# A change to a kernel

A Trainium2 kernel in raw Bass. Each change is traced through the code before it is run; then its result is given, and at the end why.

## The inputs

From the reference program:

~~~python
kernel_name = 'mk_gnn_preln_d2_gnn_r8_118a41'
~~~

The reference program's inputs, by name, type and shape:

~~~text
x: float32 [12500, 128]
src: int32 [200000]
dst: int32 [200000]
edge_attr_50: float32 [200000, 50]
L0_gnn_W_rel: float32 [128, 128]
L0_gnn_W_root: float32 [128, 128]
L0_gnn_b_rel: float32 [128]
L1_gnn_We1: float32 [50, 128]
L1_gnn_be1: float32 [128]
L1_gnn_We2: float32 [128, 128]
L1_gnn_be2: float32 [128]
L1_gnn_Wn1: float32 [128, 128]
L1_gnn_bn1: float32 [128]
L1_gnn_Wn2: float32 [128, 128]
L1_gnn_bn2: float32 [128]
~~~

## The kernel

This version passes the check below.

~~~python
from contextlib import ExitStack
import concourse.bass as bass
from concourse import mybir
F32 = mybir.dt.float32
I32 = mybir.dt.int32
ALU = mybir.AluOpType
ACT = mybir.ActivationFunctionType
AX = mybir.AxisListType
P = 128
N_NODES = 12500
N_EDGES = 200000
D = 128
D_EDGE = 50
EPS = 1e-5
TB = 4
BLOCK = TB * P
N_BLOCKS = -(-N_EDGES // BLOCK)
U = 17
ITERS = N_BLOCKS // U
assert ITERS * U == N_BLOCKS
GROUPS = -(-N_NODES // BLOCK)
N_PAD = GROUPS * BLOCK
BLOCKS_PAD = 512
BASE_MAX = N_PAD - P
HALF = 9
EF_BLOCKS = 3
EF_GROUPS = -(-U // EF_BLOCKS)
assert EF_GROUPS % 2 == 0
LATE = GROUPS - (ITERS - 1)
LATE_STEPS = -(-GROUPS // LATE)
assert LATE > 0 and BASE_MAX > N_NODES and LATE * LATE_STEPS - GROUPS < LATE
def build(nc, x, src_cols, dst_cols, dst_blocks, ef_blocks, w_rel_t, w_root_t, b_rel, we1, be1, we2, be2,
          wn1, bn1, wn2, bn2, out):
    h1_rows = nc.dram_tensor("h1_rows", (N_PAD, D), F32, kind="Internal").ap()
    y_rows = nc.dram_tensor("y_rows", (N_PAD, D), F32, kind="Internal").ap()
    lo_dram = nc.dram_tensor("lo_dram", (P, BLOCKS_PAD // P), I32, kind="Internal").ap()
    hi_dram = nc.dram_tensor("hi_dram", (P, BLOCKS_PAD // P), I32, kind="Internal").ap()
    def node_group(rows, g):
        return rows.rearrange("(g t p) f -> g p t f", t=TB, p=P)[bass.ds(g, 1)].rearrange("g p t f -> p (g t) f")
    with ExitStack() as ctx:
        def sb(name, shape, dt=F32):
            return ctx.enter_context(nc.sbuf_tensor(name, shape, dt))
        def bank(name):
            return ctx.enter_context(nc.psum_tensor(name, [P, TB * P], F32))
        def sem(name):
            return ctx.enter_context(nc.semaphore(name))
        agg = [sb("agg0", [P, N_PAD]), sb("agg1", [P, N_PAD])]
        rows = sb("rows", [P, U, TB, D])
        onehot = sb("onehot", [P, 2, TB, P])
        idx = sb("idx", [P, U * TB], I32)
        dst_sb = sb("dst_sb", [P, N_BLOCKS, TB], I32)
        dst_rel = sb("dst_rel", [P, N_BLOCKS, TB])
        blk_sb = agg[1][:, 0:BLOCKS_PAD // P * BLOCK].bitcast(I32).rearrange("p (c e) -> p c e", e=BLOCK)
        lo_sb = sb("lo_sb", [P, BLOCKS_PAD // P], I32)
        hi_sb = sb("hi_sb", [P, BLOCKS_PAD // P], I32)
        base_all = sb("base_all", [P, BLOCKS_PAD], I32)
        hi_row = sb("hi_row", [1, BLOCKS_PAD], I32)
        base_row = sb("base_row", [1, BLOCKS_PAD], I32)
        diff_row = sb("diff_row", [1, BLOCKS_PAD], I32)
        due_row = sb("due_row", [1, N_BLOCKS], I32)
        span = sb("span", [1, 2], I32)
        plan = sb("plan", [1, 2], I32)
        iota_i = sb("iota_i", [P, P], I32)
        part_i = sb("part_i", [P, 1], I32)
        iota_f = sb("iota_f", [P, P])
        part_f = sb("part_f", [P, 1])
        ident = sb("ident", [P, P])
        eps = sb("eps", [P, 1])
        w_rel_sb, w_root_sb = sb("w_rel_sb", [D, D]), sb("w_root_sb", [D, D])
        we1_sb, we2_sb = sb("we1_sb", [D_EDGE, D]), sb("we2_sb", [D, D])
        wn1_sb, wn2_sb = sb("wn1_sb", [D, D]), sb("wn2_sb", [D, D])
        be1_col, bn1_col = sb("be1_col", [D, 1]), sb("bn1_col", [D, 1])
        b_rel_all, be2_all, bn2_all = sb("b_rel_all", [P, D]), sb("be2_all", [P, D]), sb("bn2_all", [P, D])
        e_stats, e_mv = sb("e_stats", [P, U, TB, 6]), sb("e_mv", [P, U, TB, 2])
        e_std, e_rstd, e_shift = sb("e_std", [P, U, TB]), sb("e_rstd", [P, U, TB]), sb("e_shift", [P, U, TB])
        n_stats, n_mv = sb("n_stats", [P, LATE, TB, 6]), sb("n_mv", [P, LATE, TB, 2])
        n_std, n_rstd = sb("n_std", [P, LATE, TB]), sb("n_rstd", [P, LATE, TB])
        n_shift = sb("n_shift", [P, LATE, TB])
        xs, ys = sb("xs", [P, LATE, TB, D]), sb("ys", [P, LATE, TB, D])
        def node_sets(name, k):
            return [sb(name, [P, TB, D])[:, :, :]] + [rows[:, (LATE - 1) * k + r, :, :] for r in range(LATE - 1)]
        def flat(sets):
            return [s.rearrange("p t f -> p (t f)") for s in sets]
        hs, h1s = node_sets("hs", 0), node_sets("h1s", 1)
        hT, aggT = flat(node_sets("hT", 2)), flat(node_sets("aggT", 3))
        ef = [sb("ef_a", [D_EDGE, EF_BLOCKS, BLOCK]), sb("ef_b", [D_EDGE, EF_BLOCKS, BLOCK])]
        hidden = sb("hidden", [P, 2, BLOCK])
        iota_ps = bank("iota_ps")
        seg = [bank("seg_a"), bank("seg_b")]
        hid_ps, ew_ps = bank("hid_ps"), bank("ew_ps")
        node_t, node_o = [bank("node_t"), hid_ps, ew_ps], [bank("node_o"), *seg]
        assert LATE <= 3
        s_idx_a, s_idx_b = sem("s_idx_a"), sem("s_idx_b")
        s_dst, s_blk, s_lo_out, s_hi_out = sem("s_dst"), sem("s_blk"), sem("s_lo_out"), sem("s_hi_out")
        s_lohi, s_lohi_back = sem("s_lohi"), sem("s_lohi_back")
        s_wts = sem("s_wts")
        s_iota, s_const, s_setup, s_plan = sem("s_iota"), sem("s_const"), sem("s_setup"), sem("s_plan")
        s_ident, s_pass = sem("s_ident"), sem("s_pass")
        s_rows = [[sem(f"s_rows{l}_{u}") for u in range(U)] for l in range(2)]
        s_seg = [sem("s_seg_done0"), sem("s_seg_done1")]
        s_acc = [sem("s_acc_done0"), sem("s_acc_done1")]
        s_onehot = [sem("s_onehot0"), sem("s_onehot1")]
        s_bn, s_recip, s_add = sem("s_bn"), sem("s_recip"), sem("s_add")
        s_stats, s_std, s_shift, s_h = sem("s_stats"), sem("s_std"), sem("s_shift"), sem("s_h")
        s_ef = [sem("s_ef_a"), sem("s_ef_b")]
        s_hid, s_silu, s_ew, s_msg = sem("s_hid_done"), sem("s_silu"), sem("s_ew_done"), sem("s_msg")
        s_nx, s_nh, s_nhT, s_nT, s_nbias = sem("s_nx"), sem("s_nh"), sem("s_nhT"), sem("s_nT"), sem("s_nbias")
        s_nx1 = sem("s_nx1")
        s_nbn, s_nstats = [sem("s_nbn0"), sem("s_nbn1")], [sem("s_nstats0"), sem("s_nstats1")]
        s_nstd, s_nrecip = [sem("s_nstd0"), sem("s_nstd1")], [sem("s_nrecip0"), sem("s_nrecip1")]
        s_nshift = [sem("s_nshift0"), sem("s_nshift1")]
        s_no, s_nh1, s_ny, s_h1_out, s_y_out = sem("s_no"), sem("s_nh1"), sem("s_ny"), sem("s_h1_out"), sem("s_y_out")
        s_my, s_mhid, s_msilu, s_mo, s_mbias = sem("s_my"), sem("s_mhid"), sem("s_msilu"), sem("s_mo"), sem("s_mbias")
        s_mout, s_out = sem("s_mout"), sem("s_out")
        block = ctx.enter_context(nc.Block())
        N_WTS = 11
        def done(i, u):
            return i * U + (U + u + 1)
        def slot_free(i, u, slots):
            if u >= slots:
                return done(i, u - slots)
            return done(i, max(v for v in range(U) if v % slots == u % slots) - U)
        def hold(eng, s, value):
            eng.wait_ge(s, value)
            eng.nop(nofuse=True)
        def load_plan(eng):
            eng.wait_ge(s_plan, 1)
            passes = eng.value_load(plan[0:1, 0:1], min_val=1, max_val=-(-N_PAD // P) + 1)
            n_late = eng.value_load(plan[0:1, 1:2], min_val=1, max_val=LATE_STEPS)
            return passes, n_late
        def loop_group(it):
            return (it + (GROUPS - 1)) % GROUPS
        def late_groups(j):
            return [(j * LATE + (GROUPS - LATE + r)) % GROUPS for r in range(LATE)]
        def side_by_side(updates):
            for u in sorted(updates[0]):
                for steps in updates:
                    steps[u]()
        def updates(passes, n_late):
            return passes * ITERS + n_late * LATE
        @block.sync
        def _(sp):
            def load_idx(it, first, last, s):
                sp.dma_start(idx[:, first * TB:last * TB],
                             src_cols[:, bass.ds(it * (U * TB) + first * TB, (last - first) * TB)]).then_inc(s, 16)
            load_idx(0, 0, HALF, s_idx_a)
            load_idx(0, HALF, U, s_idx_b)
            sp.dma_start(blk_sb[:, :, :], dst_blocks.rearrange("p (c e) -> p c e", e=BLOCK)).then_inc(s_blk, 16)
            sp.dma_start(dst_sb[:, :, :], dst_cols.rearrange("p (k t) -> p k t", t=TB)).then_inc(s_dst, 16)
            sp.wait_ge(s_lohi, 2)
            sp.dma_start(lo_dram, lo_sb[:, :]).then_inc(s_lo_out, 16)
            sp.dma_start(hi_dram, hi_sb[:, :]).then_inc(s_hi_out, 16)
            lo_row = lo_dram.rearrange("p c -> (p c)").rearrange("(a k) -> a k", a=1)
            sp.wait_ge(s_lo_out, 16)
            sp.dma_start(base_row[:, :], lo_row).then_inc(s_lohi_back, 16)
            sp.dma_start(base_all[:, :], lo_row.to_broadcast([P, BLOCKS_PAD])).then_inc(s_lohi_back, 16)
            sp.wait_ge(s_hi_out, 16)
            sp.dma_start(hi_row[:, :], hi_dram.rearrange("p c -> (p c)").rearrange("(a k) -> a k", a=1)
                         ).then_inc(s_lohi_back, 16)
            for dst, w in ((w_rel_sb, w_rel_t), (w_root_sb, w_root_t), (we1_sb, we1), (we2_sb, we2),
                           (wn1_sb, wn1), (wn2_sb, wn2), (be1_col, be1), (bn1_col, bn1)):
                sp.dma_start(dst[:, :], w).then_inc(s_wts, 16)
            for dst, b in ((b_rel_all, b_rel), (be2_all, be2), (bn2_all, bn2)):
                sp.dma_start(dst[:, :], b.to_broadcast([P, D])).then_inc(s_wts, 16)
            passes, n_late = load_plan(sp)
            def node_x(groups, n):
                hold(sp, s_ny, n + 1)
                for r, g in enumerate(groups):
                    sp.dma_start(xs[:, r, :, :], node_group(x, g)).then_inc(s_nx, 16)
            with sp.Fori(0, passes) as p:
                with sp.Fori(0, ITERS) as it:
                    i = p * ITERS + it
                    node_x([loop_group(it)], i)
                    for u in range(HALF):
                        hold(sp, s_rows[0][u], i * (16 * TB) + 16 * TB)
                    load_idx(it + 1, 0, HALF, s_idx_a)
                    for u in range(HALF, U):
                        hold(sp, s_rows[0][u], i * (16 * TB) + 16 * TB)
                    load_idx(it + 1, HALF, U, s_idx_b)
            with sp.Fori(0, n_late) as j:
                node_x(late_groups(j), passes * ITERS + j * LATE)
            hold(sp, s_y_out, updates(passes, n_late) * 16)
            def node_y(groups, n):
                hold(sp, s_mout, n + 1)
                for r, g in enumerate(groups):
                    sp.dma_start(ys[:, r, :, :], node_group(y_rows, g)).then_inc(s_my, 16)
            with sp.Fori(0, passes) as p:
                with sp.Fori(0, ITERS) as it:
                    i = p * ITERS + it
                    node_y([loop_group(it)], i)
                    for u in range(HALF):
                        hold(sp, s_rows[1][u], i * (16 * TB) + 16 * TB)
                    load_idx(it + 1, 0, HALF, s_idx_a)
                    for u in range(HALF, U):
                        hold(sp, s_rows[1][u], i * (16 * TB) + 16 * TB)
                    load_idx(it + 1, HALF, U, s_idx_b)
            with sp.Fori(0, n_late) as j:
                node_y(late_groups(j), passes * ITERS + j * LATE)
        @block.gpsimd
        def _(pool):
            nc.gpsimd.iota(iota_i[:, :], pattern=[[1, P]], base=0, channel_multiplier=0)
            nc.gpsimd.iota(part_i[:, :], pattern=[[0, 1]], base=0, channel_multiplier=1)
            nc.gpsimd.iota(due_row[:, :], pattern=[[BLOCK, ITERS], [0, U]], base=0,
                           channel_multiplier=0).then_inc(s_iota, 1)
            passes_so_far = pool.alloc_register("passes_so_far")
            pool.reg_mov(passes_so_far, 1)
            def gather(layer, table, i, loads_before):
                for u in range(U):
                    if u == 0:
                        hold(pool, s_idx_a, (loads_before + i) * 16 + 16)
                    if u == HALF:
                        hold(pool, s_idx_b, (loads_before + i) * 16 + 16)
                    hold(pool, s_seg[layer], slot_free(i, u, U))
                    for t in range(TB):
                        j = u * TB + t
                        pool.indirect_dma_start(
                            out=rows[:, u, t, :], out_offset=None, in_=table,
                            in_offset=bass.IndirectOffsetOnAxis(ap=idx[:, j:j + 1], axis=0),
                        ).then_inc(s_rows[layer][u], 16)
            with pool.Fori(0, passes_so_far) as p:
                with pool.Fori(0, ITERS) as it:
                    gather(0, x, p * ITERS + it, 0)
                hold(pool, s_plan, 1)
                pool.reg_load(passes_so_far, plan[0:1, 0:1])
            passes, n_late = load_plan(pool)
            hold(pool, s_h1_out, updates(passes, n_late) * 16)
            hold(pool, s_ny, updates(passes, n_late) + 1)
            with pool.Fori(0, passes) as p:
                with pool.Fori(0, ITERS) as it:
                    gather(1, h1_rows, p * ITERS + it, passes * ITERS)
        @block.tensor
        def _(pe):
            pe.sem_inc(s_seg[0], U)
            pe.sem_inc(s_seg[1], U)
            pe.sem_inc(s_hid, U)
            pe.sem_inc(s_ew, U)
            passes, n_late = load_plan(pe)
            pe.wait_ge(s_wts, 16 * N_WTS)
            pe.wait_ge(s_ident, 1)
            def segment_sum(layer, i, u):
                pe.wait_ge(s_acc[layer], slot_free(i, u, 2))
                for t in range(TB):
                    mm = pe.matmul(seg[u % 2][:, 0:P], rows[:, u, t, :], onehot[:, u % 2, t, :],
                                   start=(t == 0), stop=(t == TB - 1))
                mm.then_inc(s_seg[layer], 1)
            def node_update0(n, r):
                def transpose():
                    pe.wait_ge(s_nh, n + 1)
                    for t in range(TB):
                        tr = pe.transpose(node_t[r][:, t * P:(t + 1) * P], hs[r][:, t, :], ident[:, :])
                    tr.then_inc(s_nhT, 1)
                def product():
                    pe.wait_ge(s_nT, n + 1)
                    for t in range(TB):
                        o = node_o[r][:, t * D:(t + 1) * D]
                        pe.matmul(o, hT[r][:, t * P:(t + 1) * P], w_root_sb[:, :], start=True, stop=False)
                        mm = pe.matmul(o, aggT[r][:, t * P:(t + 1) * P], w_rel_sb[:, :], start=False, stop=True)
                    mm.then_inc(s_no, 1)
                return {7: transpose, 9: product}
            with pe.Fori(0, passes) as p:
                with pe.Fori(0, ITERS) as it:
                    i = p * ITERS + it
                    steps = node_update0(i, 0)
                    for u in range(U):
                        if u in steps:
                            steps[u]()
                        pe.wait_ge(s_onehot[0], i * U + u + 1)
                        pe.wait_ge(s_h, i * U + u + 1)
                        segment_sum(0, i, u)
            hold(pe, s_acc[0], done(passes * ITERS, -1))
            with pe.Fori(0, n_late) as j:
                side_by_side([node_update0(passes * ITERS + j * LATE + r, r) for r in range(LATE)])
            def edge_hidden(i, u):
                g, k = u // EF_BLOCKS, u % EF_BLOCKS
                if k == 0:
                    pe.wait_ge(s_ef[g % 2], i * (8 * EF_GROUPS) + 16 * (g // 2 + 1))
                pe.matmul(hid_ps[:, :], we1_sb[:, :], ef[g % 2][:, k, :], start=True, stop=True).then_inc(s_hid, 1)
            def edge_weights(i, u):
                pe.wait_ge(s_silu, i * U + u + 1)
                for t in range(TB):
                    mm = pe.matmul(ew_ps[:, t * D:(t + 1) * D], hidden[:, u % 2, t * P:(t + 1) * P], we2_sb[:, :],
                                   start=True, stop=True)
                mm.then_inc(s_ew, 1)
            HIDDEN_AT = 2
            def node_update1(g, n, r, acc_done):
                def hidden_layer():
                    hold(pe, s_acc[1], acc_done)
                    pe.matmul(node_t[r][:, :], wn1_sb[:, :], agg[1][:, bass.ds(g * BLOCK, BLOCK)],
                              start=True, stop=True).then_inc(s_mhid, 1)
                def product():
                    pe.wait_ge(s_msilu, n + 1)
                    for t in range(TB):
                        mm = pe.matmul(node_o[r][:, t * D:(t + 1) * D], hT[r][:, t * P:(t + 1) * P], wn2_sb[:, :],
                                       start=True, stop=True)
                    mm.then_inc(s_mo, 1)
                return {HIDDEN_AT: hidden_layer, 5: product}
            with pe.Fori(0, passes) as p:
                with pe.Fori(0, ITERS) as it:
                    i = p * ITERS + it
                    steps = node_update1(loop_group(it), i, 0, done(i, HIDDEN_AT - 1))
                    edge_hidden(i, 0)
                    for u in range(U):
                        edge_weights(i, u)
                        if u + 1 < U:
                            edge_hidden(i, u + 1)
                        if u in steps:
                            steps[u]()
                        pe.wait_ge(s_msg, i * U + u + 1)
                        segment_sum(1, i, u)
            with pe.Fori(0, n_late) as j:
                side_by_side([node_update1(g, passes * ITERS + j * LATE + r, r, done(passes * ITERS, -1))
                              for r, g in enumerate(late_groups(j))])
        @block.scalar
        def _(act):
            passes, n_late = load_plan(act)
            act.wait_ge(s_const, 1)
            act.wait_ge(s_wts, 16 * N_WTS)
            def edge_std(i, u):
                act.wait_ge(s_stats, i * U + u + 1)
                nc.scalar.activation(e_std[:, u, :], e_mv[:, u, :, 1], ACT.Sqrt, bias=eps[:, :]).then_inc(s_std, 1)
            def edge_relu(i, u):
                act.wait_ge(s_shift, i * U + u + 1)
                for t in range(TB):
                    op = nc.scalar.activation(rows[:, u, t, :], rows[:, u, t, :], ACT.Relu,
                                              bias=e_shift[:, u, t:t + 1], scale=e_rstd[:, u, t:t + 1])
                op.then_inc(s_h, 1)
            def node_std(n, r, ln):
                act.wait_ge(s_nstats[ln], n + 1)
                nc.scalar.activation(n_std[:, r, :], n_mv[:, r, :, 1], ACT.Sqrt, bias=eps[:, :]).then_inc(s_nstd[ln], 1)
            def node_relu(dst, n, r, ln):
                act.wait_ge(s_nshift[ln], n + 1)
                for t in range(TB):
                    op = nc.scalar.activation(dst[:, t, :], xs[:, r, t, :], ACT.Relu,
                                              bias=n_shift[:, r, t:t + 1], scale=n_rstd[:, r, t:t + 1])
                op.then_inc((s_nh, s_nh1)[ln], 1)
            TURN_AT = 8
            def node_update0(g, n, r, acc_done, issued):
                def turned():
                    act.wait_ge(s_nhT, n + 1)
                    nc.scalar.activation(hT[r], node_t[r][:, :], ACT.Copy)
                    act.wait_ge(s_acc[0], acc_done)
                    nc.scalar.activation(aggT[r], agg[0][:, bass.ds(g * BLOCK, BLOCK)],
                                         ACT.Copy).then_inc(s_nT, 1)
                def h1():
                    node_relu(h1s[r], n, r, 1)
                    act.wait_ge(s_nh1, n + 1)
                    act.dma_start(node_group(h1_rows, g), h1s[r]).then_inc(s_h1_out, 16)
                def y():
                    act.wait_ge(s_ny, n + 2)
                    act.dma_start(node_group(y_rows, g), ys[:, r, :, :]).then_inc(s_y_out, 16)
                def stored():
                    act.wait_ge(s_h1_out, issued * 16)
                    act.wait_ge(s_y_out, issued * 16)
                return {4: lambda: node_std(n, r, 0), 6: lambda: node_relu(hs[r], n, r, 0), TURN_AT: turned,
                        11: lambda: node_std(n, r, 1), 13: h1, 15: y, 16: stored}
            with act.Fori(0, passes) as p:
                with act.Fori(0, ITERS) as it:
                    i = p * ITERS + it
                    steps = node_update0(loop_group(it), i, 0, done(i, TURN_AT - 1), i + 1)
                    edge_std(i, 0)
                    for u in range(U):
                        if u in steps:
                            steps[u]()
                        edge_relu(i, u)
                        if u + 1 < U:
                            edge_std(i, u + 1)
            hold(act, s_seg[0], done(passes * ITERS, -1))
            with act.Fori(0, n_late) as j:
                n = passes * ITERS + j * LATE
                side_by_side([node_update0(g, n + r, r, done(passes * ITERS, -1), n + LATE)
                              for r, g in enumerate(late_groups(j))])
            def node_update1(g, n, r, issued):
                def hidden_layer():
                    act.wait_ge(s_mhid, n + 1)
                    nc.scalar.activation(hT[r], node_t[r][:, :], ACT.Silu, bias=bn1_col[:, :]).then_inc(s_msilu, 1)
                def result():
                    act.wait_ge(s_mout, n + 2)
                    act.dma_start(node_group(out, g), xs[:, r, :, :]).then_inc(s_out, 16)
                def stored():
                    act.wait_ge(s_out, issued * 16)
                return {3: hidden_layer, 9: result, 14: stored}
            def load_ef(it, g):
                first, last = g * EF_BLOCKS, min((g + 1) * EF_BLOCKS, U)
                act.dma_start(ef[g % 2][:, 0:last - first, :],
                              ef_blocks[bass.ds(it * U + first, last - first)].rearrange("k c e -> c k e")
                              ).then_inc(s_ef[g % 2], 16)
            load_ef(0, 0)
            load_ef(0, 1)
            with act.Fori(0, passes) as p:
                with act.Fori(0, ITERS) as it:
                    i = p * ITERS + it
                    steps = node_update1(loop_group(it), i, 0, i + 1)
                    for u in range(U):
                        act.wait_ge(s_hid, done(i, u))
                        act.wait_ge(s_ew, slot_free(i, u, 2))
                        nc.scalar.activation(hidden[:, u % 2, :], hid_ps[:, :], ACT.Silu,
                                             bias=be1_col[:, :]).then_inc(s_silu, 1)
                        g = u // EF_BLOCKS
                        if u == min((g + 1) * EF_BLOCKS, U) - 1:
                            load_ef(it + (g + 2) // EF_GROUPS, (g + 2) % EF_GROUPS)
                        if u in steps:
                            steps[u]()
            for g in range(2):
                hold(act, s_ef[g], passes * (8 * EF_GROUPS * ITERS) + 16)
            with act.Fori(0, n_late) as j:
                n = passes * ITERS + j * LATE
                side_by_side([node_update1(g, n + r, r, n + LATE) for r, g in enumerate(late_groups(j))])
        @block.vector
        def _(dve):
            v = nc.vector
            dve.sem_inc(s_acc[0], U)
            dve.sem_inc(s_acc[1], U)
            dve.sem_inc(s_ny, 1)
            dve.sem_inc(s_mout, 1)
            v.memset(eps[:, :], EPS).then_inc(s_const, 1)
            dve.wait_ge(s_iota, 1)
            v.tensor_copy(iota_ps[:, 0:P], iota_i[:, :])
            v.tensor_copy(iota_f[:, :], iota_i[:, :])
            v.tensor_copy(part_f[:, :], part_i[:, :]).then_inc(s_setup, 1)
            dve.wait_ge(s_setup, 1)
            v.tensor_scalar(ident[:, :], iota_f[:, :], part_f[:, 0:1], None, ALU.is_equal).then_inc(s_ident, 1)
            dve.wait_ge(s_blk, 16)
            v.tensor_reduce(lo_sb[:, :], blk_sb[:, :, :], AX.X, ALU.min).then_inc(s_lohi, 1)
            v.tensor_reduce(hi_sb[:, :], blk_sb[:, :, :], AX.X, ALU.max).then_inc(s_lohi, 1)
            v.memset(agg[0][:, :], 0.0)
            dve.wait_ge(s_lohi_back, 48)
            v.tensor_tensor(diff_row[:, :], hi_row[:, :], base_row[:, :], ALU.subtract).then_inc(s_setup, 1)
            dve.wait_ge(s_setup, 2)
            v.tensor_reduce(span[:, 0:1], diff_row[:, :], AX.X, ALU.max).then_inc(s_setup, 1)
            dve.wait_ge(s_setup, 3)
            v.tensor_tensor(diff_row[:, 0:N_BLOCKS], base_row[:, 0:N_BLOCKS], due_row[:, :],
                            ALU.subtract).then_inc(s_setup, 1)
            v.tensor_scalar(plan[:, 0:1], span[:, 0:1], 7, None, ALU.arith_shift_right).then_inc(s_setup, 1)
            dve.wait_ge(s_setup, 5)
            v.tensor_reduce(span[:, 1:2], diff_row[:, 0:N_BLOCKS], AX.X, ALU.min).then_inc(s_setup, 1)
            dve.wait_ge(s_setup, 6)
            v.tensor_scalar(plan[:, 0:1], plan[:, 0:1], 1.0, None, ALU.add).then_inc(s_setup, 1)
            v.tensor_scalar(span[:, 1:2], span[:, 1:2], 0.0, 1.0 - LATE_STEPS, ALU.is_ge, ALU.mult).then_inc(s_setup, 1)
            dve.wait_ge(s_setup, 8)
            v.tensor_scalar(plan[:, 1:2], span[:, 1:2], float(LATE_STEPS), None, ALU.add).then_inc(s_plan, 1)
            passes, n_late = load_plan(dve)
            dve.wait_ge(s_dst, 16)
            def window_targets():
                return v.tensor_tensor(dst_rel[:, :, :], dst_sb[:, :, :],
                                       base_all[:, 0:N_BLOCKS].unsqueeze(2).to_broadcast([P, N_BLOCKS, TB]),
                                       ALU.subtract)
            def next_pass(n):
                v.tensor_scalar(dst_rel[:, :, :], dst_rel[:, :, :], float(P), None, ALU.subtract)
                v.tensor_scalar(base_row[:, :], base_row[:, :], float(P), float(BASE_MAX), ALU.add,
                                ALU.min).then_inc(s_pass, 1)
                dve.wait_ge(s_pass, n)
            def one_hot(layer, i, it, u):
                dve.wait_ge(s_seg[layer], slot_free(i, u, 2))
                v.tensor_tensor(onehot[:, u % 2, :, :],
                                iota_ps[:, 0:P].unsqueeze(1).to_broadcast([P, TB, P]),
                                dst_rel[:, bass.ds(it * U + u, 1), :].rearrange("p k t -> p (k t)").unsqueeze(2)
                                .to_broadcast([P, TB, P]),
                                ALU.is_equal).then_inc(s_onehot[layer], 1)
            def add_window(layer, i, it, u):
                base = dve.value_load(base_row[0:1, bass.ds(it * U + u, 1)], min_val=0, max_val=BASE_MAX)
                window = agg[layer][:, bass.ds(base, P)]
                dve.wait_ge(s_seg[layer], done(i, u))
                dve.wait_ge(s_acc[layer], done(i, u - 1))
                v.tensor_tensor(window, seg[u % 2][:, 0:P], window, ALU.add).then_inc(s_acc[layer], 1)
            def edge_stats(i, u):
                dve.wait_ge(s_rows[0][u], i * (16 * TB) + 16 * TB)
                for t in range(TB):
                    op = v.bn_stats(e_stats[:, u, t, :], rows[:, u, t, :])
                op.then_inc(s_bn, 1)
                hold(dve, s_bn, i * U + u + 1)
                for t in range(TB):
                    op = v.bn_aggr(e_mv[:, u, t, :], e_stats[:, u, t, :])
                op.then_inc(s_stats, 1)
            def edge_shift(i, u):
                dve.wait_ge(s_std, i * U + u + 1)
                v.reciprocal(e_rstd[:, u, :], e_std[:, u, :]).then_inc(s_recip, 1)
                dve.wait_ge(s_recip, i * U + u + 1)
                v.scalar_tensor_tensor(e_shift[:, u, :], e_mv[:, u, :, 0], -1.0, e_rstd[:, u, :],
                                       ALU.mult, ALU.mult).then_inc(s_shift, 1)
            def node_stats(n, r, ln):
                for t in range(TB):
                    op = v.bn_stats(n_stats[:, r, t, :], xs[:, r, t, :])
                op.then_inc(s_nbn[ln], 1)
                hold(dve, s_nbn[ln], n + 1)
                for t in range(TB):
                    op = v.bn_aggr(n_mv[:, r, t, :], n_stats[:, r, t, :])
                op.then_inc(s_nstats[ln], 1)
            def node_shift(n, r, ln):
                dve.wait_ge(s_nstd[ln], n + 1)
                v.reciprocal(n_rstd[:, r, :], n_std[:, r, :]).then_inc(s_nrecip[ln], 1)
                dve.wait_ge(s_nrecip[ln], n + 1)
                v.scalar_tensor_tensor(n_shift[:, r, :], n_mv[:, r, :, 0], -1.0, n_rstd[:, r, :],
                                       ALU.mult, ALU.mult).then_inc(s_nshift[ln], 1)
            def node_update0(n, r, loaded):
                def stats_x():
                    dve.wait_ge(s_nx, loaded * 16)
                    node_stats(n, r, 0)
                def x1():
                    dve.wait_ge(s_no, n + 1)
                    o = node_o[r][:, :].rearrange("p (t f) -> p t f", t=TB)
                    v.tensor_tensor(o, o, b_rel_all[:, :].unsqueeze(1).to_broadcast([P, TB, D]),
                                    ALU.add).then_inc(s_nbias, 1)
                    dve.wait_ge(s_nbias, n + 1)
                    v.tensor_tensor(xs[:, r, :, :], o, xs[:, r, :, :], ALU.add).then_inc(s_nx1, 1)
                    dve.wait_ge(s_nx1, n + 1)
                    node_stats(n, r, 1)
                def y():
                    dve.wait_ge(s_nh1, n + 1)
                    v.tensor_tensor(ys[:, r, :, :], xs[:, r, :, :], h1s[r], ALU.add).then_inc(s_ny, 1)
                return {2: stats_x, 4: lambda: node_shift(n, r, 0), 9: x1, 11: lambda: node_shift(n, r, 1), 13: y}
            window_targets().then_inc(s_setup, 1)
            dve.wait_ge(s_setup, 9)
            with dve.Fori(0, passes) as p:
                with dve.Fori(0, ITERS) as it:
                    i = p * ITERS + it
                    steps = node_update0(i, 0, i + 1)
                    edge_stats(i, 0)
                    edge_stats(i, 1)
                    edge_shift(i, 0)
                    for u in range(U):
                        one_hot(0, i, it, u)
                        if u + 2 < U:
                            edge_stats(i, u + 2)
                        if u + 1 < U:
                            edge_shift(i, u + 1)
                        add_window(0, i, it, u)
                        if u in steps:
                            steps[u]()
                next_pass(p + 1)
            with dve.Fori(0, n_late) as j:
                n = passes * ITERS + j * LATE
                side_by_side([node_update0(n + r, r, n + LATE) for r in range(LATE)])
            v.memset(agg[1][:, :], 0.0)
            window_targets()
            v.tensor_copy(base_row[:, :], base_all[0:1, :]).then_inc(s_setup, 1)
            dve.wait_ge(s_setup, 10)
            def message(i, u):
                dve.wait_ge(s_ew, done(i, u))
                ew = ew_ps[:, :].rearrange("p (t f) -> p t f", t=TB)
                v.tensor_tensor(ew, ew, be2_all[:, :].unsqueeze(1).to_broadcast([P, TB, D]),
                                ALU.add).then_inc(s_add, 1)
                dve.wait_ge(s_add, i * U + u + 1)
                dve.wait_ge(s_rows[1][u], i * (16 * TB) + 16 * TB)
                v.tensor_tensor(rows[:, u, :, :], ew, rows[:, u, :, :], ALU.mult).then_inc(s_msg, 1)
            def node_update1(n, r, loaded):
                def result():
                    dve.wait_ge(s_mo, n + 1)
                    o = node_o[r][:, :].rearrange("p (t f) -> p t f", t=TB)
                    v.tensor_tensor(o, o, bn2_all[:, :].unsqueeze(1).to_broadcast([P, TB, D]),
                                    ALU.add).then_inc(s_mbias, 1)
                    dve.wait_ge(s_mbias, n + 1)
                    dve.wait_ge(s_my, loaded * 16)
                    v.tensor_tensor(xs[:, r, :, :], o, ys[:, r, :, :], ALU.add).then_inc(s_mout, 1)
                return {8: result}
            with dve.Fori(0, passes) as p:
                with dve.Fori(0, ITERS) as it:
                    i = p * ITERS + it
                    steps = node_update1(i, 0, i + 1)
                    for u in range(U):
                        one_hot(1, i, it, u)
                        message(i, u)
                        add_window(1, i, it, u)
                        if u in steps:
                            steps[u]()
                next_pass(passes + p + 1)
            with dve.Fori(0, n_late) as j:
                n = passes * ITERS + j * LATE
                side_by_side([node_update1(n + r, r, n + LATE) for r in range(LATE)])
def kernel(x, src, dst, edge_attr_50, L0_gnn_W_rel, L0_gnn_W_root, L0_gnn_b_rel, L1_gnn_We1, L1_gnn_be1,
           L1_gnn_We2, L1_gnn_be2, L1_gnn_Wn1, L1_gnn_bn1, L1_gnn_Wn2, L1_gnn_bn2):
    import numpy as np
    import concourse.bacc as bacc
    from concourse.bass_utils import run_bass_kernel_spmd as run
    edges_pad = N_BLOCKS * BLOCK
    x_pad = np.zeros((N_PAD, D), np.float32)
    x_pad[:N_NODES] = x
    src_pad = np.zeros(edges_pad, np.int32)
    src_pad[:N_EDGES] = src
    dst_pad = np.full(BLOCKS_PAD * BLOCK, N_NODES, np.int32)
    dst_pad[:N_EDGES] = dst
    ef_pad = np.zeros((edges_pad, D_EDGE), np.float32)
    ef_pad[:N_EDGES] = edge_attr_50
    src_cols = src_pad.reshape(-1, P).T
    ef_cols = ef_pad.reshape(N_BLOCKS, BLOCK, D_EDGE).transpose(0, 2, 1)
    arrays = {
        "x": x_pad,
        "src_cols": np.concatenate([src_cols, src_cols[:, :U * TB]], axis=1),
        "dst_cols": dst_pad[:edges_pad].reshape(-1, P).T,
        "dst_blocks": dst_pad.reshape(P, -1),
        "ef_blocks": np.concatenate([ef_cols, ef_cols[:2 * EF_BLOCKS]]),
        "w_rel_t": np.asarray(L0_gnn_W_rel).T, "w_root_t": np.asarray(L0_gnn_W_root).T,
        "b_rel": np.asarray(L0_gnn_b_rel)[None, :],
        "we1": L1_gnn_We1, "be1": np.asarray(L1_gnn_be1)[:, None],
        "we2": L1_gnn_We2, "be2": np.asarray(L1_gnn_be2)[None, :],
        "wn1": L1_gnn_Wn1, "bn1": np.asarray(L1_gnn_bn1)[:, None],
        "wn2": L1_gnn_Wn2, "bn2": np.asarray(L1_gnn_bn2)[None, :],
    }
    arrays = {name: np.ascontiguousarray(a) for name, a in arrays.items()}
    nc = bacc.Bacc("TRN2", target_bir_lowering=False, num_devices=1)
    args = [nc.dram_tensor(name, a.shape, mybir.dt.from_np(a.dtype), kind="ExternalInput").ap()
            for name, a in arrays.items()]
    out = nc.dram_tensor("out", (N_PAD, D), F32, kind="ExternalOutput").ap()
    build(nc, *args, out)
    got = run(nc, [arrays], core_ids=[0])
    return got.results[0]["out"][:N_NODES]
~~~

## The check

Each version is built for the chip and then run in the instruction-level simulator with its race detector on. The run must end, and the outputs must be finite and agree with the reference within bounds. A version can fail by a data race, a semaphore race, a deadlock, NaN or inf, wrong values, a read of memory that it has not written, or a refusal by the build. The simulator fills memory that was never written with NaN and refuses most reads of bytes that still belong to an earlier tile.

## Change 1, to the kernel above

~~~diff
--- before.py
+++ after.py
@@ -24,6 +24,7 @@
 BASE_MAX = N_PAD - P
 HALF = 9
 EF_BLOCKS = 3
+HOT = 3
 EF_GROUPS = -(-U // EF_BLOCKS)
 assert EF_GROUPS % 2 == 0
 LATE = GROUPS - (ITERS - 1)
@@ -46,7 +47,7 @@
             return ctx.enter_context(nc.semaphore(name))
         agg = [sb("agg0", [P, N_PAD]), sb("agg1", [P, N_PAD])]
         rows = sb("rows", [P, U, TB, D])
-        onehot = sb("onehot", [P, 2, TB, P])
+        onehot = sb("onehot", [P, HOT, TB, P])
         idx = sb("idx", [P, U * TB], I32)
         dst_sb = sb("dst_sb", [P, N_BLOCKS, TB], I32)
         dst_rel = sb("dst_rel", [P, N_BLOCKS, TB])
@@ -54,7 +55,7 @@
         lo_sb = sb("lo_sb", [P, BLOCKS_PAD // P], I32)
         hi_sb = sb("hi_sb", [P, BLOCKS_PAD // P], I32)
         base_all = sb("base_all", [P, BLOCKS_PAD], I32)
-        hi_row = sb("hi_row", [1, BLOCKS_PAD], I32)
+        hi_row = agg[1][0:1, BLOCKS_PAD // P * BLOCK:BLOCKS_PAD // P * BLOCK + BLOCKS_PAD].bitcast(I32)
         base_row = sb("base_row", [1, BLOCKS_PAD], I32)
         diff_row = sb("diff_row", [1, BLOCKS_PAD], I32)
         due_row = sb("due_row", [1, N_BLOCKS], I32)
@@ -87,8 +88,9 @@
         hidden = sb("hidden", [P, 2, BLOCK])
         iota_ps = bank("iota_ps")
         seg = [bank("seg_a"), bank("seg_b")]
-        hid_ps, ew_ps = bank("hid_ps"), bank("ew_ps")
-        node_t, node_o = [bank("node_t"), hid_ps, ew_ps], [bank("node_o"), *seg]
+        hid_ps, ew_ps = [bank("hid_a"), bank("hid_b")], [bank("ew_a"), bank("ew_b")]
+        node = bank("node")
+        node_t, node_o = [node, hid_ps[0], ew_ps[0]], [node, *seg]
         assert LATE <= 3
         s_idx_a, s_idx_b = sem("s_idx_a"), sem("s_idx_b")
         s_dst, s_blk, s_lo_out, s_hi_out = sem("s_dst"), sem("s_blk"), sem("s_lo_out"), sem("s_hi_out")
@@ -232,15 +234,12 @@
         def _(pe):
             pe.sem_inc(s_seg[0], U)
             pe.sem_inc(s_seg[1], U)
-            pe.sem_inc(s_hid, U)
-            pe.sem_inc(s_ew, U)
             passes, n_late = load_plan(pe)
             pe.wait_ge(s_wts, 16 * N_WTS)
             pe.wait_ge(s_ident, 1)
-            def segment_sum(layer, i, u):
-                pe.wait_ge(s_acc[layer], slot_free(i, u, 2))
-                for t in range(TB):
-                    mm = pe.matmul(seg[u % 2][:, 0:P], rows[:, u, t, :], onehot[:, u % 2, t, :],
+            def segment_sum(layer, u):
+                for t in range(TB):
+                    mm = pe.matmul(seg[u % 2][:, 0:P], rows[:, u, t, :], onehot[:, u % HOT, t, :],
                                    start=(t == 0), stop=(t == TB - 1))
                 mm.then_inc(s_seg[layer], 1)
             def node_update0(n, r):
@@ -266,7 +265,8 @@
                             steps[u]()
                         pe.wait_ge(s_onehot[0], i * U + u + 1)
                         pe.wait_ge(s_h, i * U + u + 1)
-                        segment_sum(0, i, u)
+                        pe.wait_ge(s_acc[0], slot_free(i, u, 2))
+                        segment_sum(0, u)
             hold(pe, s_acc[0], done(passes * ITERS, -1))
             with pe.Fori(0, n_late) as j:
                 side_by_side([node_update0(passes * ITERS + j * LATE + r, r) for r in range(LATE)])
@@ -274,16 +274,18 @@
                 g, k = u // EF_BLOCKS, u % EF_BLOCKS
                 if k == 0:
                     pe.wait_ge(s_ef[g % 2], i * (8 * EF_GROUPS) + 16 * (g // 2 + 1))
-                pe.matmul(hid_ps[:, :], we1_sb[:, :], ef[g % 2][:, k, :], start=True, stop=True).then_inc(s_hid, 1)
+                pe.matmul(hid_ps[u % 2][:, :], we1_sb[:, :], ef[g % 2][:, k, :], start=True, stop=True
+                          ).then_inc(s_hid, 1)
             def edge_weights(i, u):
-                pe.wait_ge(s_silu, i * U + u + 1)
-                for t in range(TB):
-                    mm = pe.matmul(ew_ps[:, t * D:(t + 1) * D], hidden[:, u % 2, t * P:(t + 1) * P], we2_sb[:, :],
-                                   start=True, stop=True)
+                pe.wait_ge(s_silu, i * U + (u + 1))
+                for t in range(TB):
+                    mm = pe.matmul(ew_ps[u % 2][:, t * D:(t + 1) * D], hidden[:, u % 2, t * P:(t + 1) * P],
+                                   we2_sb[:, :], start=True, stop=True)
                 mm.then_inc(s_ew, 1)
             HIDDEN_AT = 2
             def node_update1(g, n, r, acc_done):
                 def hidden_layer():
+                    hold(pe, s_mout, n - r + 1)
                     hold(pe, s_acc[1], acc_done)
                     pe.matmul(node_t[r][:, :], wn1_sb[:, :], agg[1][:, bass.ds(g * BLOCK, BLOCK)],
                               start=True, stop=True).then_inc(s_mhid, 1)
@@ -294,19 +296,29 @@
                                        start=True, stop=True)
                     mm.then_inc(s_mo, 1)
                 return {HIDDEN_AT: hidden_layer, 5: product}
+            edge_hidden(0, 0)
+            edge_hidden(0, 1)
+            edge_weights(0, 0)
             with pe.Fori(0, passes) as p:
                 with pe.Fori(0, ITERS) as it:
                     i = p * ITERS + it
                     steps = node_update1(loop_group(it), i, 0, done(i, HIDDEN_AT - 1))
-                    edge_hidden(i, 0)
                     for u in range(U):
-                        edge_weights(i, u)
-                        if u + 1 < U:
-                            edge_hidden(i, u + 1)
                         if u in steps:
                             steps[u]()
-                        pe.wait_ge(s_msg, i * U + u + 1)
-                        segment_sum(1, i, u)
+                        if u + 2 < U:
+                            edge_hidden(i, u + 2)
+                            edge_weights(i, u + 1)
+                        elif u + 1 < U:
+                            edge_weights(i, u + 1)
+                            edge_hidden(i + 1, u + 2 - U)
+                        else:
+                            edge_hidden(i + 1, u + 2 - U)
+                        pe.wait_ge(s_msg, i * U + (u + 1))
+                        segment_sum(1, u)
+                        if u + 1 == U:
+                            edge_weights(i + 1, 0)
+            hold(pe, s_silu, passes * ITERS * U + 2)
             with pe.Fori(0, n_late) as j:
                 side_by_side([node_update1(g, passes * ITERS + j * LATE + r, r, done(passes * ITERS, -1))
                               for r, g in enumerate(late_groups(j))])
@@ -386,15 +398,16 @@
                               ).then_inc(s_ef[g % 2], 16)
             load_ef(0, 0)
             load_ef(0, 1)
+            def edge_silu(i, u):
+                act.wait_ge(s_hid, i * U + (u + 1))
+                nc.scalar.activation(hidden[:, u % 2, :], hid_ps[u % 2][:, :], ACT.Silu,
+                                     bias=be1_col[:, :]).then_inc(s_silu, 1)
             with act.Fori(0, passes) as p:
                 with act.Fori(0, ITERS) as it:
                     i = p * ITERS + it
                     steps = node_update1(loop_group(it), i, 0, i + 1)
                     for u in range(U):
-                        act.wait_ge(s_hid, done(i, u))
-                        act.wait_ge(s_ew, slot_free(i, u, 2))
-                        nc.scalar.activation(hidden[:, u % 2, :], hid_ps[:, :], ACT.Silu,
-                                             bias=be1_col[:, :]).then_inc(s_silu, 1)
+                        edge_silu(i, u)
                         g = u // EF_BLOCKS
                         if u == min((g + 1) * EF_BLOCKS, U) - 1:
                             load_ef(it + (g + 2) // EF_GROUPS, (g + 2) % EF_GROUPS)
@@ -402,6 +415,9 @@
                             steps[u]()
             for g in range(2):
                 hold(act, s_ef[g], passes * (8 * EF_GROUPS * ITERS) + 16)
+            edge_silu(passes * ITERS, 0)
+            edge_silu(passes * ITERS, 1)
+            hold(act, s_ew, passes * ITERS * U + 1)
             with act.Fori(0, n_late) as j:
                 n = passes * ITERS + j * LATE
                 side_by_side([node_update1(g, n + r, r, n + LATE) for r, g in enumerate(late_groups(j))])
@@ -449,9 +465,8 @@
                 v.tensor_scalar(base_row[:, :], base_row[:, :], float(P), float(BASE_MAX), ALU.add,
                                 ALU.min).then_inc(s_pass, 1)
                 dve.wait_ge(s_pass, n)
-            def one_hot(layer, i, it, u):
-                dve.wait_ge(s_seg[layer], slot_free(i, u, 2))
-                v.tensor_tensor(onehot[:, u % 2, :, :],
+            def one_hot(layer, it, u):
+                v.tensor_tensor(onehot[:, u % HOT, :, :],
                                 iota_ps[:, 0:P].unsqueeze(1).to_broadcast([P, TB, P]),
                                 dst_rel[:, bass.ds(it * U + u, 1), :].rearrange("p k t -> p (k t)").unsqueeze(2)
                                 .to_broadcast([P, TB, P]),
@@ -518,7 +533,8 @@
                     edge_stats(i, 1)
                     edge_shift(i, 0)
                     for u in range(U):
-                        one_hot(0, i, it, u)
+                        dve.wait_ge(s_seg[0], slot_free(i, u, HOT))
+                        one_hot(0, it, u)
                         if u + 2 < U:
                             edge_stats(i, u + 2)
                         if u + 1 < U:
@@ -534,13 +550,15 @@
             window_targets()
             v.tensor_copy(base_row[:, :], base_all[0:1, :]).then_inc(s_setup, 1)
             dve.wait_ge(s_setup, 10)
-            def message(i, u):
-                dve.wait_ge(s_ew, done(i, u))
-                ew = ew_ps[:, :].rearrange("p (t f) -> p t f", t=TB)
+            def edge_bias(i, u):
+                dve.wait_ge(s_ew, i * U + (u + 1))
+                ew = ew_ps[u % 2][:, :].rearrange("p (t f) -> p t f", t=TB)
                 v.tensor_tensor(ew, ew, be2_all[:, :].unsqueeze(1).to_broadcast([P, TB, D]),
                                 ALU.add).then_inc(s_add, 1)
-                dve.wait_ge(s_add, i * U + u + 1)
+            def message(i, u):
+                dve.wait_ge(s_add, i * U + (u + 1))
                 dve.wait_ge(s_rows[1][u], i * (16 * TB) + 16 * TB)
+                ew = ew_ps[u % 2][:, :].rearrange("p (t f) -> p t f", t=TB)
                 v.tensor_tensor(rows[:, u, :, :], ew, rows[:, u, :, :], ALU.mult).then_inc(s_msg, 1)
             def node_update1(n, r, loaded):
                 def result():
@@ -556,10 +574,18 @@
                 with dve.Fori(0, ITERS) as it:
                     i = p * ITERS + it
                     steps = node_update1(i, 0, i + 1)
+                    edge_bias(i, 0)
+                    one_hot(1, it, 0)
                     for u in range(U):
-                        one_hot(1, i, it, u)
                         message(i, u)
-                        add_window(1, i, it, u)
+                        if u + 1 < U:
+                            one_hot(1, it, u + 1)
+                        if u > 0:
+                            add_window(1, i, it, u - 1)
+                        if u + 1 < U:
+                            edge_bias(i, u + 1)
+                        else:
+                            add_window(1, i, it, u)
                         if u in steps:
                             steps[u]()
                 next_pass(passes + p + 1)
~~~

### Trace

1. The diff, hunk by hunk.
   - `HOT = 3`; `onehot` grows from 2 to 3 slots.
   - `hi_row` becomes a view of partition 0 of `agg[1]`, columns 2048 to 2559.
   - `hid_ps` and `ew_ps` become two banks each; `node_t[0]` and `node_o[0]` share bank `node`.
   - PE: the `sem_inc` of `s_hid` and `s_ew` by U go; `segment_sum` loses its `s_acc` wait, which layer 0 gets back inline and layer 1 does not. `hidden_layer` gains a hold on `s_mout`. Layer 1 gets a prologue, prefetch across trips, and a hold on `s_silu`.
   - ACT: `edge_silu` drops the `s_ew` wait; two extra calls and a hold follow the loop.
   - DVE: `one_hot` loses its `s_seg` wait, kept inline in layer 0 only. `message` splits into `edge_bias` and `message`, and `add_window` runs one block late.

2. Space. `onehot` adds 2048 bytes per partition and the removed `hi_row` frees 512*4 = 2048, so the net is zero. Banks: `iota_ps`, two `seg`, two `hid`, two `ew`, `node` = 8, the trn2 count. Each is [128, 512] fp32, one 2 KiB bank.

3. Who else touches the `hi_row` bytes? `blk_sb` covers columns 0 to 2047, so the two are disjoint. The sync DMA writes `hi_row`, and DVE reads it after `s_lohi_back` reaches 48, the sum of three DMAs. The next writer is DVE's `v.memset(agg[1][:, :], 0.0)`, long after `diff_row` and its waited `s_setup`. The view has shape [1, 512] I32 as before.

4. Layer 0 one-hot with three slots. `slot_free(i, 0, 3)` takes v=15, giving `done(i, -2)` = 17i+16, the value once block 15 of trip i-1 is summed. u=1 takes v=16, 17i+17; u=2 takes v=14. All match the last reader of their slot. PE still waits for `s_onehot[0]`, `s_h` and `s_acc[0]`.

5. Shared `node`, layer 0. `transpose` writes it, ACT copies it to `hT` before the copy carrying `s_nT`, and `product` waits for `s_nT` before overwriting. DVE's `x1` reads it. Could the next transpose arrive early? It needs `s_nh` n+1, which needs `s_nshift[0]`, issued by DVE after the previous `x1`. In the late loop all `stats_x` of trip j+1 follow every `x1` of trip j. Ordered.

6. Shared `node`, layer 1. `hidden_layer` overwrites what DVE's `result` read. `hold(pe, s_mout, n - r + 1)`: `s_mout` starts at 1, so with r=0, n=i it demands i results finished. In a late trip n-r is the trip's base, so all earlier results are done, which also frees `seg[0]` and `seg[1]` as `node_o`. `product` waits for `s_msilu`, after ACT read `node`.

7. Counts without the U offset. `s_hid`: prologue 2, then 15 from u=0..14 plus 2 prefetches = 17 per trip. `s_ew`: prologue 1, then 16 plus 1. `s_silu`: 17 per trip plus 2 at the end. Waits `i * U + (u + 1)` fit: block (0,0) needs 1, (1,0) needs 18. The final holds, 17N+2 on `s_silu` and 17N+1 on `s_ew`, are exact totals.

8. `hid_ps[u % 2]`. `edge_hidden(i, u + 2)` overwrites the bank that silu(u) read; `edge_weights(i, u)` in the earlier body waited for silu(u). U is odd, so blocks 16 and next 0 both use bank 0. Does the prefetch collide? At u=15 the `elif` runs `edge_weights(i, 16)` first, which waits for silu(16), then `edge_hidden(i + 1, 0)`. At u=16 bank 1 was released by silu(15).

9. `hidden` without the `s_ew` wait. silu(u+2) rewrites the slot that `edge_weights(u)` reads. It waits for `s_hid` of `edge_hidden(u+2)`, issued behind those matmuls; the Trainium skill's TensorE page says matmuls start and complete in program order. Wrap: next silu(0) waits for `edge_hidden(i+1, 0)`, behind `edge_weights(16)`. Next silu(2) waits for a matmul in body 0, behind `edge_weights(i+1, 0)`.

10. `ew_ps`. `edge_weights(u+1)` in body u writes the bank last read by `message(u-1)`, whose `s_msg` PE waited for in body u-1. Wrap: blocks 16 and next 0 share bank 0, and `edge_weights(i + 1, 0)` stands after the `s_msg` wait of block 16. Next block 1 needs message(15), already waited. DVE's bias and product are joined by `s_add`.

11. `seg` without `s_acc`. `segment_sum(u)` needs `add_window(u-2)` finished. DVE issues that in body u-1, before `edge_bias(u)` and `message(u)`; `s_msg` comes from the latter, and the skill calls VectorE's queue strict FIFO, with a pipeline drain before the next op. More directly, `message(u)` waits for `s_add` of an instruction behind the add. For next u=0, `add_window(16)` precedes `edge_bias(0)`, so bank 0 is safe despite 16 and 0 sharing it.

12. `onehot` without `s_seg`, layer 1. `one_hot(u+1)` replaces the slot of block u-2. In body u-1 `add_window(u-2)` waited for exactly that sum. For u+1=1 the old user is block 16, waited by the previous trip's tail; for 0 it is 15; for 2 it is 14; for 3 it is block 0, waited in body 1. PE sees the new slot through `s_msg`, since `one_hot(u)` precedes `message(u)`.

13. Is there a cycle? PE body 2 holds for `add_window(1)`, run in DVE body 2 after `message(2)`. That needs `edge_weights(2)` from PE body 1 and silu(2), before ACT's step 3. ACT's step 9 waits for DVE's step 8, behind `edge_bias(9)`; `edge_silu(i, 9)` runs before `steps[9]`, and its hidden matmul is in PE body 7. Last trip: `edge_weights(i+1, 0)` needs the extra silu, which waits only for `s_ef` and `s_hid`. No cycle.

14. Prefetch data. Loads give each `s_ef` 16 plus 48 per trip; the final `edge_hidden` wait of 48N+16 is met. At it=22 the load starts at block 391, inside the 397 blocks of `ef_blocks`. `load_ef` follows a silu that waited for the group's last matmul.

15. Junctions. The prologue writes `hid_ps[0]` and `ew_ps[0]`, last read by ACT's late copies, which the late `product` waited for by `s_nT`. The late layer 1 write to `hid_ps[0]` follows the `s_silu` hold; to `ew_ps[0]` it follows PE's own matmul and the completed adds.

16. Every removed wait has a replacement in the new order. The riskiest access is layer 1's write of `seg[u % 2]` across the odd wrap, closed by `pe.wait_ge(s_msg, i * U + (u + 1))` with both adds placed before the next trip's `edge_bias(i, 0)`. The forecast is a pass; the remaining doubt is how the race detector credits same-engine order.

Verdict before the run: it passes the check (chance of passing: 88 in 100).

### Result

The version passed the check. It also gave the right result on a Trainium2 chip.

## Why change 1 passed

A near version deadlocked:

~~~text
DeadlockException: Deadlock detected!
simulate(): machine quiescent with 7 timeline(s) still parked — deadlock:
  Core 0: DVE waits for PE, PE waits for DVE.
  The program has branches, so an instruction said to be still to come may never run.
  Core 0: DVE is stuck at I-4013 (TensorTensor, kernel.py:566): s_mo (Sem192) is 23 and must be >= 24. PE I-1662 (Matmult, kernel.py:295) would add 1, but comes 10 instructions after I-1630, where PE is stuck; 2 more instructions would add to it.
[cut]
~~~

From that version to this one:

~~~diff
--- before.py
+++ after.py
@@ -286,5 +286,5 @@
             def node_update1(g, n, r, acc_done):
                 def hidden_layer():
-                    pe.wait_ge(s_mout, n + 1)
+                    hold(pe, s_mout, n - r + 1)
                     hold(pe, s_acc[1], acc_done)
                     pe.matmul(node_t[r][:, :], wn1_sb[:, :], agg[1][:, bass.ds(g * BLOCK, BLOCK)],
@@ -319,4 +319,5 @@
                         if u + 1 == U:
                             edge_weights(i + 1, 0)
+            hold(pe, s_silu, passes * ITERS * U + 2)
             with pe.Fori(0, n_late) as j:
                 side_by_side([node_update1(g, passes * ITERS + j * LATE + r, r, done(passes * ITERS, -1))
~~~

The shared bank `node` makes the new wait on `s_mout` necessary: `hidden_layer` overwrites what DVE's `result` read. The danger lies in the late loop, where `side_by_side` runs `hidden_layer` for r=0, 1 and 2 (key `HIDDEN_AT`, 2) before any `product` (key 5).

The near version waited with `pe.wait_ge(s_mout, n + 1)`. Its `s_mo` of 23 fits one pass of 23 trips, so n is 23, 24 and 25 in the first late trip. `s_mout` starts at 1 and stands at 24. The wait for r=0 passes. For r=1 it needs 25, the result of r=0, which needs `s_mo` of 24 from a `product` that PE issues later. That is the message's ring: DVE needs `s_mo` 24, and the matmul that adds it comes 10 instructions after I-1630, where PE is stuck. That I-1630 is the r=1 wait is likely; the message does not print it.

`hold(pe, s_mout, n - r + 1)` asks 24 for all three r. In later late trips it asks for all results of the earlier ones, enough to free `node` and both `seg` banks. The rule comes from the code's order and counts, and the message confirms the cycle. The other differing line, the `s_silu` hold, has no part in this cycle.

The trace in hindsight. The forecast was right. Step 6 decided it: it found that `n - r` is the late trip's base, so the wait asks only for earlier results. It used this for the overwrite of `node` and `seg`, however, and did not say that `n + 1` would close a cycle. Step 13 asked about cycles, but traced the main loop and its last prefetch, and did not run the late loop, where the near version stopped. Steps 8 to 12 hold when recounted, odd wrap included. The pass settles for the checker the doubt in step 16 about same-engine order. The right result on a chip is a separate finding.

To carry over. When a wait is added to a step that several updates run side by side, compute its value for each r and check that no required increment comes from a step which the same engine issues after the wait.
